# A change to a kernel

A Trainium2 kernel in raw Bass. Each change is traced through the code before it is run; then its result is given, and at the end why.

## The inputs

From the reference program:

~~~python
kernel_name = 'mk_sandwich_d2_jaxref_r8_5852d9'
~~~

The reference program's inputs, by name, type and shape:

~~~text
L0_attn_x: float32 [4, 512, 256]
L0_attn_Wq: float32 [256, 2048]
L0_attn_Wk: float32 [256, 2048]
L0_attn_Wv: float32 [256, 2048]
L0_attn_Wo: float32 [2048, 256]
L0_attn_betas: float32 [1, 16, 1, 128]
L0_ffn_router_w: float32 [8, 256]
L0_ffn_w_gate_up: float32 [8, 256, 1024]
L0_ffn_w_down: float32 [8, 512, 256]
L0_ffn_shared_gate_up: float32 [256, 1024]
L0_ffn_shared_down: float32 [512, 256]
L1_attn_Wq: float32 [256, 256]
L1_attn_Wk: float32 [256, 256]
L1_attn_Wv: float32 [256, 256]
L1_attn_Wo: float32 [256, 256]
L1_ffn_weight: float32 [256, 256]
L1_ffn_scale_weight: float32 [256]
L1_ffn_bias: float32 [256]
~~~

## The kernel

This version passes the check below. Parts that the changes do not touch are left out, as marked.

~~~python
from contextlib import ExitStack
import concourse.bass as bass
from concourse import mybir
P = 128
B, S, D = 4, 512, 256
H, DK, SEG = 16, 128, 64
NSEG = S // SEG
NJ = S // P
NT = B * NJ
DC = D // P
MEM = DK + 1
EPS = 1e-5
# ... lines 13 to 18 stand in the diff
MASKED = -1e30
ALU = mybir.AluOpType
ACT = mybir.ActivationFunctionType
AX = mybir.AxisListType
F32 = mybir.dt.float32
ds = bass.ds
# ... lines 25 to 29 left out
def plan_banks():
# ... lines 31 to 46 left out
    used, turn, bank = [0] * 4, {}, {}
    for n in range(-1, H + 1):
        for at, name in enumerate(full):
            kind = name[0]
# ... lines 51 to 61 left out
class Body:
# ... lines 63 to 65 left out
        self.par = first % 2
# ... lines 67 to 69 left out
    def count(self, per_body, c=0):
# ... lines 71 to 79 left out
def sandwich(nc, dram, out):
    with ExitStack() as ctx:
# ... lines 82 to 85 left out
        def sems(name, n):
            return [sem(f"{name}{i}") for i in range(n)]
# ... lines 88 to 90 left out
        ident = sb("ident", [P, P])
# ... lines 92 to 94 left out
        stats = sb("stats", [P, NT, 6])
# ... lines 96 to 98 left out
        minushalf = sb("minushalf", [P, NJ])
# ... lines 100 to 106 left out
        Y = sb("Y", [P, H, D])
# ... lines 108 to 139 left out
        x1 = carve(NT, D)
        wgu = carve(E + 1, DC, 2 * F)
        wdn = carve(E + 1, FC, D)
        shared = carve(NT, D)
# ... lines 144 to 148 left out
        yj = carve(2, D)
# ... lines 150 to 160 left out
        before = carve(NT, E)
# ... lines 162 to 175 left out
        lnst = carve(4, 6)
        lnm = carve(LNS * 4, 2)
        lnv = carve(LNS * 4)
        lnr = carve(LNS * 4)
# ... lines 180 to 187 left out
        x3 = carve(2, NJ, D)
        xn3 = carve(2, NJ, D)
# ... lines 190 to 194 left out
        lnout = carve(2, NJ, D)
# ... lines 196 to 198 left out
        x2_d = nc.dram_tensor("residual", [B * S, D], F32).ap()
# ... lines 200 to 226 left out
        mem_copied = sems("mem_copied", 2)
        read_done = sems("read_done", 2)
        rden_ready = sems("rden_ready", 2)
        fromm_ready = sems("fromm_ready", 2)
        delta_ready = sems("delta_ready", 2)
# ... lines 232 to 241 left out
        experts_loaded = sem("experts_loaded")
        post_consts = sem("post_consts")
        ln_step = sem("ln_step")
        ln_var = sem("ln_var")
        ln_rstd = sem("ln_rstd")
        x1_ready = sem("x1_ready")
# ... lines 248 to 250 left out
        xrow_ready = sem("xrow_ready")
        x_turned = sem("x_turned")
        xj_copied = sem("xj_copied")
        x_used = sem("x_used")
# ... lines 255 to 266 left out
        down_done = sem("down_done")
        y_out = sem("y_out")
        x2_stored = sem("x2_stored")
        xn2_ready = sem("xn2_ready")
        x2_turned = sem("x2_turned")
        x2T_copied = sem("x2T_copied")
        o_done = sem("o_done")
        o_used = sem("o_used")
        x3_ready = sem("x3_ready")
        xn3_ready = sem("xn3_ready")
        t3_done = sem("t3_done")
        x3T_copied = sem("x3T_copied")
        f_done = sem("f_done")
        f_used = sem("f_used")
        x4_ready = sem("x4_ready")
        kv_step = sem("kv_step")
# ... lines 283 to 289 stand in the diff
        vh_done = sems("vh_done", 2)
        x4_stored = sems("x4_stored", 2)
        by_head = "b (i h r) d -> h (b i) r d"
        x_h = dram["L0_attn_x"].rearrange(by_head, h=H, r=4)
        x2_h = x2_d.rearrange("(g h r) d -> h g r d", h=H, r=4)
# ... lines 295 to 301 stand in the diff
        def sigma_places(m, b, qk):
            pairs = sqk[:, m, b].rearrange("p s c -> p (s c)").rearrange("p (j x) -> p j x", j=NJ)
            if qk:
                return pairs[:, :, SEG:3 * SEG]
# ... lines 306 to 309 left out
        def bodies(eng, body):
            body(Body(-1))
            body(Body(0))
            with eng.Fori(0, (H - 2) // 2) as turn:
# ... lines 314 to 318 left out
        def _(sp):
            for b in range(B):
                sp.dma_start(xin[:, b], x_v[b]).then_inc(loaded_x[b], 16)
            sp.wait_ge(consts, 12)
            xs_t = xs_d.rearrange("(t p) d -> p t d", p=P)
            sp.dma_start(xs_t[:, 0:NT], Y[:]).then_inc(xs_zeroed, 16)
            sp.dma_start(xs_t[:, NT:JOBS], Y[:, 0:JOBS - NT]).then_inc(xs_zeroed, 16)
            sp.dma_start(braw, beta_v.partition_broadcast(P)).then_inc(loaded_beta, 16)
            def load_w(g, par):
                for c in range(3):
                    sp.dma_start(wqkv[:, par, c], w_v[c][:, :, ds(g * DK, DK)]).then_inc(w_loaded[par], 16)
            load_w(0, 0)
            load_w(1, 1)
            sp.dma_start(wo, wo_v).then_inc(wo_loaded, 16)
            def load_next(g, par):
                sp.wait_ge(proj_done, g - 1)
# ... lines 335 to 338 left out
            sp.wait_ge(attn_done, 1)
            for t in range(NT):
                sp.dma_start(x1[:, t], x_h[t]).then_inc(x1_loaded[t // 4], 16)
            sp.dma_start(rwraw[0:E, :], dram["L0_ffn_router_w"]).then_inc(small_loaded, 16)
            sp.dma_start(bias, dram["L1_ffn_bias"].partition_broadcast(P)).then_inc(small_loaded, 16)
            with nc.allow_non_contiguous_dma("256 numbers"):
                sp.dma_start(wscale, dram["L1_ffn_scale_weight"].rearrange("(c p) -> p c", p=P)).then_inc(small_loaded, 16)
            for w, name in enumerate(["L1_attn_Wq", "L1_attn_Wk", "L1_attn_Wv", "L1_attn_Wo", "L1_ffn_weight"]):
                sp.dma_start(l1raw[:, w], dram[name].rearrange("(c p) n -> p c n", p=P)).then_inc(l1_loaded, 16)
            sp.dma_start(wgu[:, E], dram["L0_ffn_shared_gate_up"].rearrange("(c p) n -> p c n", p=P)).then_inc(shared_loaded, 16)
            sp.dma_start(wdn[:, E], dram["L0_ffn_shared_down"].rearrange("(c p) n -> p c n", p=P)).then_inc(shared_loaded, 16)
            for e in range(E):
                sp.dma_start(wgu[:, e], dram["L0_ffn_w_gate_up"][e].rearrange("(c p) n -> p c n", p=P)).then_inc(experts_loaded, 16)
                sp.dma_start(wdn[:, e], dram["L0_ffn_w_down"][e].rearrange("(c p) n -> p c n", p=P)).then_inc(experts_loaded, 16)
            sp.wait_ge(xs_scattered, 16 * NT)
            def load_rows(j, par):
                sp.wait_ge(x_turned, j + ROUTED - 1)
                sp.dma_start(xrow[:, par], xs_d[ds(j * P, P), :]).then_inc(xs_loaded[par], 16)
            with sp.Fori(0, JOBS // 2) as pair:
# ... lines 358 to 366 stand in the diff
            out_v = out.rearrange("b (j p) d -> b p j d", p=P)
            for b in range(2):
                sp.dma_start(x2n[:, b], x2_v[b]).then_inc(x2n_loaded[b], 16)
            for b in range(B):
                sp.wait_ge(x4_ready, b + 1)
                sp.dma_start(out_v[b], x4[:, b % 2]).then_inc(x4_stored[b % 2], 16)
                if b + 2 < B:
                    sp.dma_start(x2n[:, b % 2], x2_v[b + 2]).then_inc(x2n_loaded[b % 2], 16)
            for par in range(2):
                sp.wait_ge(x4_stored[par], 16 * (B // 2))
        @block.gpsimd
        def _(pool):
            pool.memset(ident[:], 0.0).then_inc(consts, 1)
# ... lines 380 to 382 left out
            pool.memset(minushalf[:], -0.5).then_inc(consts, 1)
            pool.memset(delta[:], 1.0).then_inc(consts, 1)
            pool.memset(Y[:], 0.0).then_inc(consts, 1)
# ... lines 386 to 396 left out
            for b in range(B):
                pool.wait_ge(x_var, b + 1)
                pool.tensor_tensor(rstd[:, b * NJ:(b + 1) * NJ], vareps[:, b * NJ:(b + 1) * NJ], minushalf[:],
                                   ALU.pow).then_inc(x_rstd, 1)
            def body(n):
                if not n.heads_on:
                    return
                for b in range(B):
                    for qk in range(2):
                        t = 2 * b + qk
                        pool.wait_ge(raw_ready, n.count(2 * B, 2 * B + t + 1))
                        if n.first >= 0 or t >= 2:
                            pool.wait_ge(sigma_done, n.count(2 * B, 2 * B + t - 1))
                        pool.tensor_tensor(plus1[:, t % 2], raw[:, qk, b], seed_r[:, 0, DK:MEM].to_broadcast([P, S]),
                                           ALU.add).then_inc(plus1_done, 1)
# ... lines 412 to 418 left out
            pool.iota(jobi.bitcast(mybir.dt.int32), [[1, JOBS + 1]], base=0, channel_multiplier=0).then_inc(post_consts, 1)
            pool.wait_ge(post_consts, 5)
            pool.tensor_copy(down8, chosen[:, 0:E].bitcast(mybir.dt.int32)).then_inc(post_consts, 1)
            pool.tensor_copy(jobno, jobi.bitcast(mybir.dt.int32)).then_inc(post_consts, 1)
# ... lines 423 to 433 stand in the diff
                pool.wait_ge(xs_ready, t + 1)
# ... lines 435 to 441 stand in the diff
                store_y(pair * 2 + 1, 1)
            store_y(JOBS - 1, 0)
            pool.wait_ge(y_stored[0], 16 * ((JOBS + 1) // 2))
            pool.wait_ge(y_stored[1], 16 * (JOBS // 2))
# ... lines 446 to 453 stand in the diff
            for b in range(B):
                dve.wait_ge(loaded_x[b], 16)
                for j in range(NJ):
                    dve.bn_stats(stats[:, b * NJ + j], xin[:, b, j]).then_inc(x_stats, 1)
                for j in range(NJ):
                    t = b * NJ + j
                    dve.wait_ge(x_stats, NJ * 2 * b + j + 1)
                    dve.bn_aggr(mv[:, t], stats[:, t]).then_inc(x_stats, 1)
                dve.wait_ge(x_stats, NJ * 2 * (b + 1))
                dve.tensor_scalar(vareps[:, b * NJ:(b + 1) * NJ], mv[:, b * NJ:(b + 1) * NJ, 1], EPS, None,
                                  ALU.add).then_inc(x_var, 1)
            for b in range(B):
                dve.wait_ge(x_rstd, b + 1)
                for j in range(NJ):
                    t = b * NJ + j
                    dve.tensor_scalar(xnorm[:, b, j], xin[:, b, j], mv[:, t, 0:1], rstd[:, t:t + 1],
                                      ALU.subtract, ALU.mult).then_inc(x_normed, 1)
            dve.wait_ge(beta_e, 1)
            dve.tensor_scalar(b1, b1, 1.0, None, ALU.add).then_inc(beta_step, 1)
# ... lines 473 to 476 left out
            def combine(n, j, back):
# ... lines 478 to 480 left out
                for r in range(2):
                    dve.wait_ge(fromm_ready[r], n.count(NSEG, 2 * j + 2 - NSEG * back))
                dve.wait_ge(rinv_ready, n.count(B, B - B * back))
# ... lines 484 to 491 left out
            def deltas(n, i):
                o, k = own(i), own(i + 1)
                for r in range(2):
                    dve.wait_ge(read_done[r], n.count(NSEG, i + 1))
# ... lines 496 to 498 left out
                    dve.wait_ge(rden_ready[r], n.count(NSEG, i + 1))
# ... lines 500 to 505 left out
            def scores_shift(n, b):
# ... lines 507 to 509 left out
                dve.tensor_tensor(sm[:, b % 2], w, mask[:].unsqueeze(1).to_broadcast([P, NJ, SEG]),
                                  ALU.add).then_inc(freed[n.BANK[name]], 1)
                dve.wait_ge(freed[n.BANK[name]], n.turn(name) + 1)
                dve.tensor_reduce(rowmax[:, b % 2], sm[:, b % 2], AX.X, ALU.max).then_inc(max_ready, 1)
                dve.wait_ge(max_ready, n.count(B, B + b + 1))
                dve.tensor_tensor(sm[:, b % 2], sm[:, b % 2],
                                  rowmax[:, b % 2].unsqueeze(2).to_broadcast([P, NJ, SEG]),
                                  ALU.subtract).then_inc(score_shifted, 1)
            def row_sums(n, b):
                dve.wait_ge(probs_ready, n.count(B, B + b + 1))
                dve.tensor_reduce(rowsum[:, b], pbd[:, b], AX.X, ALU.add).then_inc(sum_ready, 1)
                dve.wait_ge(sum_ready, n.count(B, B + b + 1))
                dve.reciprocal(rinv[:, 1 - n.par, b], rowsum[:, b]).then_inc(rinv_ready, 1)
            def values(n, b):
# ... lines 524 to 527 left out
                dve.tensor_tensor(vb[:, 1 - n.par, b], w, bB[:, ds(g * P, P)].unsqueeze(1).to_broadcast([P, NJ, P]),
                                  ALU.mult).then_inc(vb_ready, 1)
                dve.wait_ge(vb_ready, n.count(B, B + b + 1))
                dve.tensor_tensor(v1[:, 1 - n.par, b], w, vb[:, 1 - n.par, b], ALU.subtract).then_inc(freed[n.BANK[name]], 1)
            def sigmas(n, b):
                for qk in range(2):
# ... lines 534 to 536 left out
                    dve.wait_ge(plus1_done, n.count(2 * B, 2 * B + t + 1))
# ... lines 538 to 542 left out
            def body(n):
                for i in range(NSEG):
                    if i % 2 == 0:
                        if i == 0 and n.tail:
                            combine(n, NJ - 1, 1)
                        elif i and n.chain:
# ... lines 549 to 558 left out
                        if n.heads_on and SUM_AT[b] == i:
                            row_sums(n, b)
                    for b in range(B):
                        if n.heads_on and QK_AT[b] == i:
# ... lines 563 to 605 stand in the diff
            dve.wait_ge(small_loaded, 48)
            for c in range(DC):
                dve.tensor_scalar(l1raw[:, 4, c], l1raw[:, 4, c], wscale[:, c:c + 1], None, ALU.mult).then_inc(wscaled, 1)
            def norm_row(u, t, par):
                if not (isinstance(u, int) and u < 2):
                    dve.wait_ge(x_turned, u - 1)
                dve.tensor_scalar(xrow[:, par], x1[:, ds(t, 1)].rearrange("p a d -> p (a d)"),
                                  lnm[:, ds(t + 4 * NJ, 1), 0], lnr[:, ds(t + 4 * NJ, 1)],
                                  ALU.subtract, ALU.mult).then_inc(xrow_ready, 1)
            def top(t, par):
                dve.wait_ge(x_used, t + 1)
                dve.tensor_copy(logit[:, ds(t, 1)].rearrange("p a e -> p (a e)"),
                                mflat[par][:, 0:E]).then_inc(logit_copied, 1)
            norm_row(0, 0, 0)
            for t in range(2):
                norm_row(t + 1, t + 1, (t + 1) % 2)
                top(t, t % 2)
            with dve.Fori(1, NT // 2 - 1) as pair:
# ... lines 624 to 662 left out
            chain(dve.tensor_tensor_scan(ends, ones[:, 0:E], tilesf, 0.0, ALU.mult, ALU.add))
            chain(dve.tensor_tensor(starts, ends, tilesf, ALU.subtract))
            chain(dve.tensor_scalar(starts, starts, float(P), None, ALU.mult))
            chain(dve.tensor_tensor(running, running, wide(starts, NT, 2), ALU.add))
            chain(dve.tensor_tensor(before, mflat[0][:, 0:NT * E].rearrange("p (t e) -> p t e", e=E),
                                    running.rearrange("p e t -> p t e"), ALU.add))
            chain(dve.tensor_tensor(before, before, onehot, ALU.mult))
            chain(dve.tensor_reduce(posf, before, AX.X, ALU.add))
            chain(dve.tensor_copy(posi, posf))
            for t in range(NT):
                dve.tensor_scalar(Y[:, t], x1[:, t], lnm[:, 4 * NJ + t, 0:1], gate[:, t:t + 1],
                                  ALU.subtract, ALU.mult).then_inc(xs_ready, 1)
            chain(dve.tensor_tensor(later, jobno.unsqueeze(2).to_broadcast([P, JOBS + 1, E]), wide(ends, JOBS + 1, 1),
                                    ALU.is_ge))
            chain(dve.tensor_reduce(jobe, later, AX.X, ALU.add))
            chain(dve.tensor_scalar(jobi.bitcast(mybir.dt.int32), jobe, float(E - 1), None, ALU.min))
            def hidden(n, par):
# ... lines 680 to 705 stand in the diff
                dve.wait_ge(qkv_done[e], 3 * b + 3)
                qb, kb, vbk = (work[0:3] if e == 0 else [work[3], flat[0], flat[1]])
                dve.tensor_tensor(kv[:, e], kbuf[:, e], vbk[:, 0:S], ALU.mult).then_inc(kv_step, 1)
                dve.wait_ge(kv_step, 2 * (2 * b + e) + 1)
                dve.tensor_tensor_scan(kvt[:, e], ones[:, 0:1].to_broadcast([P, S]), kv[:, e], 0.0,
                                       ALU.mult, ALU.add).then_inc(kv_step, 1)
                dve.wait_ge(kv_step, 2 * (2 * b + e) + 2)
                dve.scalar_tensor_tensor(out=vh[:, b % 2, e], in0=kvt[:, e], scalar=DENOM, in1=qb[:, 0:S],
                                         op0=ALU.mult, op1=ALU.mult).then_inc(vh_done[e], 1)
            running_sums(0, 0)
            running_sums(0, 1)
# ... lines 717 to 744 stand in the diff
                for jj in range(2):
                    dve.wait_ge(f_done, 2 * b + jj + 1)
# ... lines 747 to 754 stand in the diff
                dve.tensor_tensor(x4[:, m], lnout[:, m], x3[:, m], ALU.add).then_inc(x4_ready, 1)
        @block.scalar
        def _(act):
            act.wait_ge(loaded_beta, 16)
            act.activation(b1, braw, ACT.Exp, scale=-1.0).then_inc(beta_e, 1)
            for b in range(B):
                for c in range(DC):
                    g = b * DC + c
                    act.wait_ge(xT_written[g % 4], g // 4 + 1)
                    act.copy(xT[:, c, b], work[g % 4][:]).then_inc(xT_copied, 1)
            act.wait_ge(consts, 12)
            def copy_out(n, name, dst):
# ... lines 767 to 771 left out
                act.copy(dst, w).then_inc(freed[k], 1)
            def project_copies(n, b):
                for qk in range(2):
# ... lines 775 to 777 left out
                    act.copy(raw[:, qk, b], work[k][:]).then_inc(raw_ready, 1)
                    act.activation(sigma_places(1 - n.par, b, qk), like(work[k][:], qk), ACT.Exp)\
                        .then_inc(freed[k], 1)
            def from_memory(n, i):
                o = own(i)
                for r in range(2):
                    act.wait_ge(rden_ready[r], n.count(NSEG, i + 1))
# ... lines 785 to 789 left out
            def mem_copy(n, i):
                for r in range(2):
                    act.wait_ge(mem_written[r], n.count(NSEG, i + 2))
                    act.copy(mem[:, 2 * r:2 * r + 2, 0:MEM], memp[r][:, :, 0:MEM]).then_inc(mem_copied[r], 1)
            def body(n):
                m = 1 - n.par
                for i in range(NSEG):
# ... lines 797 to 820 left out
                    for b in range(B):
                        if n.heads_on and SC_AT[b] == i:
                            act.wait_ge(score_shifted, n.count(B, B + b + 1))
# ... lines 824 to 833 left out
            act.copy(rowmax[:, 0], rowmax[:, 1]).then_inc(attn_done, 1)
            act.wait_ge(attn_done, 1)
            for w in range(5):
                act.wait_ge(l1_turned, w + 1)
                to = wqkvT[:, w] if w < 3 else wofT[:, w - 3]
                act.copy(to.rearrange("p c d -> p (c d)"), work[w % 4][:]).then_inc(l1_copied, 1)
            act.wait_ge(l1_turned, 6)
            act.copy(rwT.rearrange("p c e -> p (c e)"), work[1][:, 0:DC * E]).then_inc(l1_copied, 1)
            def row_turned(u, par):
                act.wait_ge(x_turned, u + 1)
                if not (isinstance(u, int) and u < 2):
                    act.wait_ge(x_used, u - 1)
                act.copy(xj[:, par], flat[par][:, 0:D]).then_inc(xj_copied, 1)
            for u in range(2):
                row_turned(u, u % 2)
            with act.Fori(1, NT // 2) as pair:
                for par in range(2):
                    row_turned(pair * 2 + par, par)
            row_turned(SHARED, 0)
            act.wait_ge(top_done, 1)
            act.activation(gate, toplogit, ACT.Exp, scale=-1.0).then_inc(gate_exp, 1)
            def silu(n, par):
                act.wait_ge(x_used, n + NT + 1)
                act.activation(sgate[:, par], work[2 * par][:], ACT.Silu).then_inc(silu_done, 1)
# ... lines 858 to 891 stand in the diff
            with act.Fori(1, (JOBS - 1) // 2 - 1) as pair:
# ... lines 893 to 913 stand in the diff
            keys(0, 0)
            keys(0, 1)
            for b in range(B):
                if b + 1 < B:
                    keys(b + 1, 0)
                for jj in range(2):
                    act.wait_ge(t3_done, 2 * b + jj + 1)
                    act.copy(x3T[:, b % 2, 2 * jj:2 * jj + 2].rearrange("p j d -> p (j d)"),
                             mflat[jj][:, 0:2 * D]).then_inc(x3T_copied, 1)
# ... lines 923 to 925 left out
        def _(pe):
            pe.wait_ge(consts, 12)
            for b in range(B):
                pe.wait_ge(x_normed, NJ * (b + 1))
                for c in range(DC):
                    g = b * DC + c
# ... lines 932 to 936 left out
            pe.wait_ge(xT_copied, DC * B)
# ... lines 938 to 946 left out
            def project_qk(n, b):
                m = 1 - n.par
                for qk in range(2):
                    w, done = into(n, ("qk"[qk], b))
# ... lines 951 to 954 left out
                    ins.then_inc(done, 1)
# ... lines 956 to 958 left out
            def project_v(n, b):
                m = 1 - n.par
                w, done = into(n, ("V", b))
# ... lines 962 to 965 left out
                ins.then_inc(done, 1)
            def turn_keys(n, b):
                m = 1 - n.par
                pe.wait_ge(sigma_done, n.count(2 * B, 2 * B + 2 * b + 2))
                w, done = into(n, ("sk", b))
# ... lines 971 to 974 left out
            def scores(n, b):
                consumed(n, ("k", b))
                w, done = into(n, ("sc", b))
# ... lines 978 to 982 left out
            def turn_probs(n, b):
                pe.wait_ge(probs_ready, n.count(B, B + b + 1))
                w, done = into(n, ("PT", b))
# ... lines 986 to 990 left out
            def probs_values(n, j):
                w, done = into(n, ("PV", j))
# ... lines 993 to 995 left out
            def turn_att(n, j, back):
                pe.wait_ge(att_ready, n.count(NJ, j + 1 - NJ * back))
                consumed(n, ("PV", j), back)
                w, done = into(n, ("attT", j))
# ... lines 1000 to 1002 left out
            def project_out(n):
# ... lines 1004 to 1006 left out
                w, done = into(n, ("Wo",))
# ... lines 1008 to 1066 left out
            for w in range(5):
                if w == 4:
                    pe.wait_ge(wscaled, DC)
                    pe.wait_ge(l1_copied, 1)
                for c in range(DC):
                    for r in range(DC):
                        ins = pe.transpose(work[w % 4][:, c * D + r * P:c * D + (r + 1) * P],
                                           l1raw[:, w, r, c * P:(c + 1) * P], ident[:])
# ... lines 1075 to 1077 left out
            for c in range(DC):
                ins = pe.transpose(work[1][:, c * E:(c + 1) * E], rwraw[0:E, c * P:(c + 1) * P], ident[0:E, 0:E])
            ins.then_inc(l1_turned, 1)
            pe.wait_ge(l1_copied, 6)
            def turn_row(u, par):
                if not (isinstance(u, int) and u < 2):
                    pe.wait_ge(xj_copied, u - 1)
                for c in range(DC):
# ... lines 1086 to 1092 stand in the diff
                if not (isinstance(t, int) and t < 2):
                    pe.wait_ge(logit_copied, t - 1)
                for c in range(DC):
                    ins = pe.matmul(mflat[par][:, 0:E], xj[:, par, c * P:(c + 1) * P], rwT[:, c], start=(c == 0),
                                    stop=(c == DC - 1))
                ins.then_inc(x_used, 1)
            turn_norm(0, 0)
            for t in range(2):
                turn_norm(t + 1, (t + 1) % 2)
                logits(t, t % 2)
            with pe.Fori(1, NT // 2 - 1) as pair:
                for par in range(2):
                    turn_norm(pair * 2 + (par + 1), 1 - par)
                    logits(pair * 2 + par, par)
            for t in range(NT - 2, NT):
                turn_norm(t + 1, (t + 1) % 2)
                logits(t, t % 2)
            def gate_up(n, par, e):
                pe.wait_ge(xj_copied, n + NT + 1)
                if not (isinstance(n, int) and n < 2):
                    pe.wait_ge(h_ready, n - 1)
                for half in range(2):
                    for c in range(DC):
                        ins = pe.matmul(work[2 * par + half][:], xj[:, par, c * P:(c + 1) * P],
                                        wgu[:, e, c, half * F:(half + 1) * F] if isinstance(e, int) else
                                        wgu_flat[:, ds(e * (DC * 2 * F) + (c * 2 * F + half * F), F)],
                                        start=(c == 0), stop=(c == DC - 1))
                ins.then_inc(x_used, 1)
            def turn_hidden(n, par):
                pe.wait_ge(h_ready, n + 1)
                if not (isinstance(n, int) and n == 0):
                    pe.wait_ge(hT_copied, n)
                for k in range(FC):
                    ins = pe.transpose(mflat[0][:, k * P:(k + 1) * P], hrow[:, par, k * P:(k + 1) * P], ident[:])
                ins.then_inc(hT_turned, 1)
            def down(n, par, e):
                pe.wait_ge(hT_copied, n + 1)
                if not (isinstance(n, int) and n == 0):
                    pe.wait_ge(y_out, n)
                for k in range(FC):
                    ins = pe.matmul(mflat[1][:, 0:D], hcol[:, par, k * P:(k + 1) * P],
                                    wdn[:, e, k] if isinstance(e, int) else
                                    wdn_flat[:, ds(e * (FC * D) + k * D, D)],
                                    start=(k == 0), stop=(k == FC - 1))
                ins.then_inc(down_done, 1)
# ... lines 1138 to 1140 left out
            gate_up(0, 0, E)
            turn_norm(SHARED + 1, 1)
# ... lines 1143 to 1145 left out
            pe.matmul(mflat[0][:, 0:NT * E], tri, hot, start=True, stop=True).then_inc(ranks_done, 1)
            pe.matmul(mflat[1][:, 0:NT * E], ones, hot, start=True, stop=True).then_inc(ranks_done, 1)
            pe.wait_ge(xs_ready, 1)
            def shared_tile(n, par):
                turn_hidden(n - 1, par)
                gate_up(n, 1 - par, E)
                down(n - 1, par, E)
# ... lines 1153 to 1201 stand in the diff
                    pe.wait_ge(vh_done[e], b)
                for w in (1, 2, 0):
                    for c in range(DC):
                        ins = pe.matmul(banks[w][:, 0:S], wqkvT[:, w, c, e * P:(e + 1) * P],
                                        x2T[:, c, b * S:(b + 1) * S], start=(c == 0), stop=(c == DC - 1))
                    ins.then_inc(qkv_done[e], 1)
            pe.wait_ge(x2T_copied, NT)
            project(0, 0)
            project(0, 1)
            pe.wait_ge(y_out, NT + JOBS)
            for b in range(B):
                m = b % 2
                for e in range(2):
                    pe.wait_ge(vh_done[e], b + 1)
                for jj in range(2):
                    if b:
                        pe.wait_ge(f_used, 2 * b)
                    for x in range(2):
                        for e in range(2):
                            j = 2 * jj + x
                            ins = pe.matmul(mflat[jj][:, x * D:(x + 1) * D], vh[:, m, e, j * P:(j + 1) * P], wofT[:, 0, e],
# ... lines 1223 to 1226 left out
                for jj in range(2):
                    pe.wait_ge(xn3_ready, NJ * b + 2 * jj + 2)
                    pe.wait_ge(o_used, NJ * b + 2 * jj + 2)
# ... lines 1230 to 1262 left out
~~~

## The check

Each version is built for the chip and then run in the instruction-level simulator with its race detector on. The run must end, and the outputs must be finite and agree with the reference within bounds. A version can fail by a data race, a semaphore race, a deadlock, NaN or inf, wrong values, a read of memory that it has not written, or a refusal by the build. The simulator fills memory that was never written with NaN and refuses most reads of bytes that still belong to an earlier tile.

## Change 1, to the kernel above

~~~diff
--- before.py
+++ after.py
@@ -13,6 +13,9 @@
 E, F = 8, 512
 FC = F // P
 JOBS = NT + E - 1
+EARLY = NT // 2
+LATE = EARLY + JOBS
+NJOBS = NT + JOBS
 LNS = 4 * NJ + 3 * B
 DENOM = float(D) ** 0.5 / S
 SCALE = float(DK) ** -0.5
@@ -283,7 +286,7 @@
         x1_loaded = sems("x1_loaded", NJ)
         xs_loaded = sems("xs_loaded", 2)
         y_stored = sems("y_stored", 2)
-        y_gathered = sems("y_gathered", NJ)
+        y_gathered = sems("y_gathered", NT // 2)
         x2n_loaded = sems("x2n_loaded", 2)
         k_copied = sems("k_copied", 2)
         qkv_done = sems("qkv_done", 2)
@@ -295,7 +298,16 @@
         flat = [readp[r][:].rearrange("p a c -> p (a c)") for r in range(2)]
         mflat = [memp[r][:].rearrange("p a c -> p (a c)") for r in range(2)]
         posi = pos.bitcast(mybir.dt.uint32)
-        SHARED, ROUTED = NT, 2 * NT
+        SHARED, ROUTED = NT, NT + EARLY
+        X2_LAG = 4
+        def late_groups():
+            for i in range(NT // 2 + 1):
+                if i:
+                    yield "x2", i - 1
+                if i < NT // 2:
+                    yield "moe", i
+        def slot(kind, p):
+            return {"moe": 2 * NT, "x2": 3 * NT}[kind] + 2 * p
         block = ctx.enter_context(nc.Block())
         def own(i):
             return slice(SEG * (i % 2), SEG * (i % 2) + SEG)
@@ -358,9 +370,9 @@
                 load_rows(pair * 2, 0)
                 load_rows(pair * 2 + 1, 1)
             load_rows(JOBS - 1, 0)
-            for g in range(NJ):
-                sp.wait_ge(x1_ready, NJ + g + 1)
-                for t in range(4 * g, 4 * g + 4):
+            for p in range(NT // 2):
+                sp.wait_ge(x1_ready, NJ + p + 1)
+                for t in (2 * p, 2 * p + 1):
                     sp.dma_start(x2_h[t], x1[:, t]).then_inc(x2_stored, 16)
             sp.wait_ge(x2_stored, 16 * NT)
             x2_v = x2_d.rearrange("(b j p) d -> b p j d", j=NJ, p=P)
@@ -423,11 +435,12 @@
             pool.memset(resets[:, :, 0], 0.0).then_inc(post_consts, 1)
             pool.affine_select(out=tri, in_=tri, compare_op=ALU.is_ge, fill=0.0, base=-1,
                                pattern=[[1, P]], channel_multiplier=-1).then_inc(post_consts, 1)
-            def rstds(k):
-                pool.wait_ge(ln_var, k + 1)
-                pool.tensor_tensor(lnr[:, 4 * k:4 * k + 4], lnv[:, 4 * k:4 * k + 4], minushalf[:],
-                                   ALU.pow).then_inc(ln_rstd, 1)
-            for k in range(2 * NJ):
+            groups = [0]
+            def rstds(k, n=4):
+                groups[0] += 1
+                pool.wait_ge(ln_var, groups[0])
+                pool.tensor_tensor(lnr[:, k:k + n], lnv[:, k:k + n], minushalf[:, 0:n], ALU.pow).then_inc(ln_rstd, 1)
+            for k in range(0, 2 * NT, 4):
                 rstds(k)
             pool.wait_ge(xs_zeroed, 32)
             for t in range(NT):
@@ -435,7 +448,7 @@
                 pool.indirect_dma_start(out=xs_d, out_offset=bass.IndirectOffsetOnAxis(posi[:, t:t + 1], 0),
                                         in_=Y[:, t], in_offset=None).then_inc(xs_scattered, 16)
             def store_y(j, par):
-                pool.wait_ge(y_out, j + NT + 1)
+                pool.wait_ge(y_out, j + EARLY + 1)
                 pool.dma_start(ys_d[ds(j * P, P), :], yj[:, par]).then_inc(y_stored[par], 16)
             with pool.Fori(0, JOBS // 2) as pair:
                 store_y(pair * 2, 0)
@@ -446,8 +459,10 @@
             for t in range(NT):
                 pool.indirect_dma_start(out=Y[:, t], out_offset=None, in_=ys_d,
                                         in_offset=bass.IndirectOffsetOnAxis(posi[:, t:t + 1], 0))\
-                    .then_inc(y_gathered[t // 4], 16)
-            for k in range(2 * NJ, LNS):
+                    .then_inc(y_gathered[t // 2], 16)
+            for kind, p in late_groups():
+                rstds(slot(kind, p), 2)
+            for k in range(4 * NT, 4 * LNS, 4):
                 rstds(k)
         @block.vector
         def _(dve):
@@ -563,43 +578,43 @@
                             sigmas(n, b)
             bodies(dve, body)
             dve.wait_ge(attn_done, 1)
-            done = [0, 0]
+            done = [0, 0, 0]
             def step(ins):
                 done[0] += 1
                 ins.then_inc(ln_step, 1)
-            def ln_stats(tiles):
-                k = done[1]
-                for x in range(4):
+            def ln_stats(tiles, k=None, n=4):
+                if k is None:
+                    k = done[2]
+                    done[2] += n
+                for x in range(n):
                     step(dve.bn_stats(lnst[:, x], tiles[:, x]))
-                for x in range(4):
-                    dve.wait_ge(ln_step, done[0] - 3)
-                    step(dve.bn_aggr(lnm[:, 4 * k + x], lnst[:, x]))
+                for x in range(n):
+                    dve.wait_ge(ln_step, done[0] - n + 1)
+                    step(dve.bn_aggr(lnm[:, k + x], lnst[:, x]))
                 dve.wait_ge(ln_step, done[0])
-                dve.tensor_scalar(lnv[:, 4 * k:4 * k + 4], lnm[:, 4 * k:4 * k + 4, 1], EPS, None,
-                                  ALU.add).then_inc(ln_var, 1)
+                dve.tensor_scalar(lnv[:, k:k + n], lnm[:, k:k + n, 1], EPS, None, ALU.add).then_inc(ln_var, 1)
                 done[1] += 1
-            def ln_apply(to, tiles, k, signal=None):
-                dve.wait_ge(ln_rstd, k + 1)
-                for x in range(4):
-                    ins = dve.tensor_scalar(to[:, x], tiles[:, x], lnm[:, 4 * k + x, 0:1],
-                                            lnr[:, 4 * k + x:4 * k + x + 1], ALU.subtract, ALU.mult)
+                return k, done[1]
+            def ln_apply(to, tiles, stats, signal=None, n=4):
+                k, count = stats
+                dve.wait_ge(ln_rstd, count)
+                for x in range(n):
+                    ins = dve.tensor_scalar(to[:, x], tiles[:, x], lnm[:, k + x, 0:1],
+                                            lnr[:, k + x:k + x + 1], ALU.subtract, ALU.mult)
                     if signal is not None:
                         ins.then_inc(signal, 1)
-                    elif x == 3:
+                    elif x == n - 1:
                         step(ins)
             def group(a, g):
                 return a[:, 4 * g:4 * g + 4]
-            def residual(g, k):
-                ln_apply(group(Y, g), group(Y, g), k)
+            of_y = [ln_stats(group(Y, g)) for g in range(NJ)]
+            for g in range(NJ):
+                dve.wait_ge(x1_loaded[g], 64)
+                ln_apply(group(Y, g), group(Y, g), of_y[g])
                 dve.wait_ge(ln_step, done[0])
                 dve.tensor_tensor(group(x1, g), group(x1, g), group(Y, g), ALU.add).then_inc(x1_ready, 1)
-                dve.wait_ge(x1_ready, k % NJ + 1 + (NJ if k >= 2 * NJ else 0))
+                dve.wait_ge(x1_ready, g + 1)
                 ln_stats(group(x1, g))
-            for g in range(NJ):
-                ln_stats(group(Y, g))
-            for g in range(NJ):
-                dve.wait_ge(x1_loaded[g], 64)
-                residual(g, g)
             dve.wait_ge(ln_rstd, 2 * NJ)
             dve.wait_ge(post_consts, 9)
             dve.wait_ge(l1_loaded, 16 * 5)
@@ -680,26 +695,48 @@
                 dve.wait_ge(silu_done, n + 1)
                 dve.tensor_tensor(hrow[:, par], sgate[:, par], work[2 * par + 1][:], ALU.mult).then_inc(h_ready, 1)
             hidden(0, 0)
-            with dve.Fori(0, (NT - 2) // 2) as pair:
+            with dve.Fori(0, (EARLY - 2) // 2) as pair:
                 for par in range(2):
                     n = pair * 2 + (par + 1)
                     norm_row(n + (SHARED + 1), n + 1, par)
                     hidden(n, 1 - par)
-            hidden(NT - 1, 1)
+            hidden(EARLY - 1, 1)
             with dve.Fori(0, JOBS // 2) as pair:
                 for par in range(2):
-                    hidden(pair * 2 + (NT + par), par)
-            hidden(NT + JOBS - 1, 0)
-            dve.wait_ge(y_out, NT)
-            for g in range(NJ):
-                dve.wait_ge(y_gathered[g], 64)
-                step(dve.tensor_tensor(group(Y, g), group(Y, g), group(shared, g), ALU.add))
+                    hidden(pair * 2 + (EARLY + par), par)
+            norm_row(SHARED + LATE, EARLY, LATE % 2)
+            hidden(LATE - 1, 0)
+            def two(a, p):
+                return a[:, 2 * p:2 * p + 2]
+            stats_of = {}
+            def moe_sum(p):
+                dve.wait_ge(y_gathered[p], 32)
+                dve.wait_ge(y_out, 2 * p + 2 if 2 * p < EARLY else 2 * p + 2 + JOBS)
+                step(dve.tensor_tensor(two(Y, p), two(Y, p), two(shared, p), ALU.add))
                 dve.wait_ge(ln_step, done[0])
-                ln_stats(group(Y, g))
-            for g in range(NJ):
-                residual(g, 2 * NJ + g)
-            for g in range(NJ):
-                ln_apply(group(Y, g), group(x1, g), 3 * NJ + g, xn2_ready)
+                stats_of["moe", p] = ln_stats(two(Y, p), slot("moe", p), 2)
+            def make_x2(p):
+                ln_apply(two(Y, p), two(Y, p), stats_of["moe", p], n=2)
+                dve.wait_ge(ln_step, done[0])
+                dve.tensor_tensor(two(x1, p), two(x1, p), two(Y, p), ALU.add).then_inc(x1_ready, 1)
+                dve.wait_ge(x1_ready, NJ + p + 1)
+                stats_of["x2", p] = ln_stats(two(x1, p), slot("x2", p), 2)
+            def norm_x2(p):
+                ln_apply(two(Y, p), two(x1, p), stats_of["x2", p], xn2_ready, 2)
+            def x2_work(i):
+                for lag, what in ((2, norm_x2), (1, make_x2), (0, moe_sum)):
+                    if 0 <= i - lag < NT // 2:
+                        what(i - lag)
+            for t in range(EARLY, NT):
+                n = t + JOBS
+                if t + 1 < NT:
+                    norm_row(SHARED + n + 1, t + 1, (n + 1) % 2)
+                hidden(n, n % 2)
+                if t > EARLY:
+                    x2_work(t - EARLY - 1)
+            for i in range(NT - EARLY - 1, NT // 2 + 2):
+                x2_work(i)
+            done[2] = 4 * NT
             def running_sums(b, e):
                 c = 3 * (2 * b + e)
                 dve.wait_ge(k_copied[e], b + 1)
@@ -717,28 +754,27 @@
             for b in range(B):
                 m = b % 2
                 pair = lambda jj: mflat[jj][:, 0:2 * D].rearrange("p (x d) -> p x d", x=2)
-                k = done[1]
+                k = done[2]
                 for x in range(NJ):
                     if x % 2 == 0:
                         dve.wait_ge(o_done, 2 * b + x // 2 + 1)
                     step(dve.bn_stats(lnst[:, x], pair(x // 2)[:, x % 2]))
                 for x in range(NJ):
                     dve.wait_ge(ln_step, done[0] - 3)
-                    step(dve.bn_aggr(lnm[:, 4 * k + x], lnst[:, x]))
+                    step(dve.bn_aggr(lnm[:, k + x], lnst[:, x]))
                 dve.wait_ge(ln_step, done[0])
-                dve.tensor_scalar(lnv[:, 4 * k:4 * k + 4], lnm[:, 4 * k:4 * k + 4, 1], EPS, None,
-                                  ALU.add).then_inc(ln_var, 1)
+                dve.tensor_scalar(lnv[:, k:k + 4], lnm[:, k:k + 4, 1], EPS, None, ALU.add).then_inc(ln_var, 1)
                 done[1] += 1
-                dve.wait_ge(ln_rstd, k + 1)
+                done[2] += 4
+                dve.wait_ge(ln_rstd, done[1])
                 for x in range(NJ):
-                    dve.tensor_scalar(lnout[:, m, x], pair(x // 2)[:, x % 2], lnm[:, 4 * k + x, 0:1],
-                                      lnr[:, 4 * k + x:4 * k + x + 1], ALU.subtract, ALU.mult).then_inc(o_used, 1)
+                    dve.tensor_scalar(lnout[:, m, x], pair(x // 2)[:, x % 2], lnm[:, k + x, 0:1],
+                                      lnr[:, k + x:k + x + 1], ALU.subtract, ALU.mult).then_inc(o_used, 1)
                 dve.wait_ge(o_used, NJ * (b + 1))
                 dve.wait_ge(x2n_loaded[m], 16 * (b // 2 + 1))
                 dve.tensor_tensor(x3[:, m], lnout[:, m], x2n[:, m], ALU.add).then_inc(x3_ready, 1)
                 dve.wait_ge(x3_ready, b + 1)
-                ln_stats(x3[:, m])
-                ln_apply(xn3[:, m], x3[:, m], k + 1, xn3_ready)
+                ln_apply(xn3[:, m], x3[:, m], ln_stats(x3[:, m]), xn3_ready)
                 if b + 1 < B:
                     running_sums(b + 1, 0)
                     running_sums(b + 1, 1)
@@ -747,8 +783,7 @@
                     dve.tensor_tensor(lnout[:, m, 2 * jj:2 * jj + 2], pair(jj), bias.unsqueeze(1).to_broadcast([P, 2, D]),
                                       ALU.add).then_inc(f_used, 1)
                 dve.wait_ge(f_used, 2 * b + 2)
-                ln_stats(lnout[:, m])
-                ln_apply(lnout[:, m], lnout[:, m], k + 2)
+                ln_apply(lnout[:, m], lnout[:, m], ln_stats(lnout[:, m]))
                 dve.wait_ge(ln_step, done[0])
                 if b >= 2:
                     dve.wait_ge(x4_stored[m], 16 * (b // 2))
@@ -858,34 +893,33 @@
             def turned_hidden(n, par):
                 act.wait_ge(hT_turned, n + 1)
                 act.copy(hcol[:, par], mflat[0][:, 0:F]).then_inc(hT_copied, 1)
-            def give_shared(n):
+            def give_shared(n, t):
                 act.wait_ge(down_done, n + 1)
-                act.copy(shared[:, ds(n, 1)].rearrange("p a d -> p (a d)"), mflat[1][:, 0:D]).then_inc(y_out, 1)
+                act.copy(shared[:, ds(t, 1)].rearrange("p a d -> p (a d)"), mflat[1][:, 0:D]).then_inc(y_out, 1)
             row_turned(SHARED + 1, 1)
             silu(0, 0)
-            with act.Fori(0, (NT - 2) // 2) as pair:
+            with act.Fori(0, (EARLY - 2) // 2) as pair:
                 for par in range(2):
                     n = pair * 2 + (par + 1)
                     turned_hidden(n - 1, par)
                     silu(n, 1 - par)
-                    give_shared(n - 1)
+                    give_shared(n - 1, n - 1)
                     row_turned(n + (SHARED + 1), par)
-            turned_hidden(NT - 2, 0)
-            silu(NT - 1, 1)
-            give_shared(NT - 2)
-            turned_hidden(NT - 1, 1)
-            give_shared(NT - 1)
-            row_turned(ROUTED, 0)
-            row_turned(ROUTED + 1, 1)
-            silu(NT, 0)
+            for n in (EARLY - 1, EARLY):
+                turned_hidden(n - 1, (n - 1) % 2)
+                silu(n, n % 2)
+                give_shared(n - 1, n - 1)
+                row_turned(n + SHARED + 1, (n + 1) % 2)
+            def give_routed(j, par, stored):
+                act.wait_ge(down_done, j + (EARLY + 1))
+                if stored is not None:
+                    act.wait_ge(y_stored[par], stored)
+                act.copy(yj[:, par], mflat[1][:, 0:D]).then_inc(y_out, 1)
             def routed_tile(pair, par):
-                n = pair * 2 + (NT + par + 1)
+                n = pair * 2 + (EARLY + par + 1)
                 turned_hidden(n - 1, par)
                 silu(n, 1 - par)
-                act.wait_ge(down_done, n)
-                if not isinstance(pair, int):
-                    act.wait_ge(y_stored[par], pair * 16)
-                act.copy(yj[:, par], mflat[1][:, 0:D]).then_inc(y_out, 1)
+                give_routed(pair * 2 + par, par, None if isinstance(pair, int) else pair * 16)
                 row_turned(n + (SHARED + 1), par)
             for par in range(2):
                 routed_tile(0, par)
@@ -893,21 +927,29 @@
                 for par in range(2):
                     routed_tile(pair, par)
             for j in range(JOBS - 2, JOBS + 1):
-                n = NT + j
-                par = (j - 1) % 2
-                turned_hidden(n - 1, par)
-                if j < JOBS:
-                    silu(n, 1 - par)
-                act.wait_ge(down_done, n)
-                act.wait_ge(y_stored[par], 16 * ((j - 1) // 2))
-                act.copy(yj[:, par], mflat[1][:, 0:D]).then_inc(y_out, 1)
-                if j + 1 < JOBS:
-                    row_turned(n + SHARED + 1, par)
+                n = EARLY + j
+                turned_hidden(n - 1, (n - 1) % 2)
+                silu(n, n % 2)
+                give_routed(j - 1, (j - 1) % 2, 16 * ((j - 1) // 2))
+                row_turned(n + SHARED + 1, (n + 1) % 2)
             x2T_v = x2T.rearrange("p c (g t r) -> p t c g r", t=NT, r=4)
-            for t in range(NT):
-                act.wait_ge(x2_turned, t + 1)
-                act.copy(x2T_v[:, t], flat[t % 2][:, 0:D].rearrange("p (c g r) -> p c g r", c=DC, r=4))\
-                    .then_inc(x2T_copied, 1)
+            def copy_x2T(p):
+                for t in (2 * p, 2 * p + 1):
+                    act.wait_ge(x2_turned, t + 1)
+                    act.copy(x2T_v[:, t], flat[t % 2][:, D:2 * D].rearrange("p (c g r) -> p c g r", c=DC, r=4))\
+                        .then_inc(x2T_copied, 1)
+            for t in range(EARLY + 1, NT + 1):
+                n = t + JOBS
+                turned_hidden(n - 1, (n - 1) % 2)
+                if t < NT:
+                    silu(n, n % 2)
+                give_shared(n - 1, t - 1)
+                if t + 1 < NT:
+                    row_turned(n + SHARED + 1, (n + 1) % 2)
+                if t - EARLY >= X2_LAG:
+                    copy_x2T(t - EARLY - X2_LAG)
+            for p in range(NT - EARLY - X2_LAG + 1, NT // 2):
+                copy_x2T(p)
             def keys(b, e):
                 act.wait_ge(qkv_done[e], 3 * b + 1)
                 act.copy(kbuf[:, e], (work[1] if e == 0 else flat[0])[:, 0:S]).then_inc(k_copied[e], 1)
@@ -1086,7 +1128,7 @@
                     ins = pe.transpose(flat[par][:, c * P:(c + 1) * P], xrow[:, par, c * P:(c + 1) * P], ident[:])
                 ins.then_inc(x_turned, 1)
             def turn_norm(u, par):
-                pe.wait_ge(xrow_ready, u + 1)
+                pe.wait_ge(xrow_ready, u + 1 - JOBS if isinstance(u, int) and u >= SHARED + LATE else u + 1)
                 turn_row(u, par)
             def logits(t, par):
                 pe.wait_ge(xj_copied, t + 1)
@@ -1153,49 +1195,61 @@
                 turn_norm(n + (SHARED + 1), par)
             for par in range(2):
                 shared_tile(par + 1, par)
-            with pe.Fori(1, (NT - 2) // 2) as pair:
+            with pe.Fori(1, (EARLY - 2) // 2) as pair:
                 for par in range(2):
                     shared_tile(pair * 2 + (par + 1), par)
-            turn_hidden(NT - 2, 0)
-            gate_up(NT - 1, 1, E)
-            down(NT - 2, 0, E)
-            turn_hidden(NT - 1, 1)
-            down(NT - 1, 1, E)
-            pe.wait_ge(experts_loaded, 32 * E)
             jobi_i = jobi.bitcast(mybir.dt.int32)
             def expert(j):
                 return pe.value_load(jobi_i[0:1, ds(j, 1)], min_val=0, max_val=E - 1)
-            def turn_sorted(j, par):
-                pe.wait_ge(xs_loaded[par], loads(j))
+            def turn_sorted(j, par, loads):
+                pe.wait_ge(xs_loaded[par], loads)
                 turn_row(j + ROUTED, par)
-            loads = lambda j: 16 * (j // 2 + 1)
-            turn_sorted(0, 0)
-            turn_sorted(1, 1)
-            gate_up(NT, 0, expert(0))
+            turn_hidden(EARLY - 2, 0)
+            gate_up(EARLY - 1, 1, E)
+            down(EARLY - 2, 0, E)
+            turn_sorted(0, 0, 16)
+            pe.wait_ge(experts_loaded, 32 * E)
+            turn_hidden(EARLY - 1, 1)
+            gate_up(EARLY, 0, expert(0))
+            down(EARLY - 1, 1, E)
+            turn_sorted(1, 1, 16)
             with pe.Fori(0, (JOBS - 1) // 2 - 1) as pair:
                 for par in range(2):
                     j = pair * 2 + (par + 1)
-                    turn_hidden(j + (NT - 1), par)
-                    gate_up(j + NT, 1 - par, expert(j))
-                    down(j + (NT - 1), par, expert(j - 1))
-                    pe.wait_ge(xs_loaded[par], pair * 16 + 32)
-                    turn_row(j + (ROUTED + 1), par)
+                    turn_hidden(j + (EARLY - 1), par)
+                    gate_up(j + EARLY, 1 - par, expert(j))
+                    down(j + (EARLY - 1), par, expert(j - 1))
+                    turn_sorted(j + 1, par, pair * 16 + 32)
             for j in range(JOBS - 2, JOBS + 1):
-                par = (j - 1) % 2
-                turn_hidden(j + NT - 1, par)
-                if j < JOBS:
-                    gate_up(j + NT, 1 - par, expert(j))
-                down(j + NT - 1, par, expert(j - 1))
+                n = EARLY + j
+                turn_hidden(n - 1, (n - 1) % 2)
+                gate_up(n, n % 2, expert(j) if j < JOBS else E)
+                down(n - 1, (n - 1) % 2, expert(j - 1))
                 if j + 1 < JOBS:
-                    turn_sorted(j + 1, par)
-            pe.wait_ge(xj_copied, 2 * NT + JOBS)
-            for t in range(NT):
-                pe.wait_ge(xn2_ready, t + 1)
-                if t >= 2:
-                    pe.wait_ge(x2T_copied, t - 1)
-                for c in range(DC):
-                    ins = pe.transpose(flat[t % 2][:, c * P:(c + 1) * P], Y[:, t, c * P:(c + 1) * P], ident[:])
-                ins.then_inc(x2_turned, 1)
+                    turn_sorted(j + 1, (j + 1) % 2, 16 * ((j + 1) // 2 + 1))
+                else:
+                    turn_norm(n + SHARED + 1, (n + 1) % 2)
+            def turn_x2(p):
+                for t in (2 * p, 2 * p + 1):
+                    pe.wait_ge(xn2_ready, t + 1)
+                    if t >= 2:
+                        pe.wait_ge(x2T_copied, t - 1)
+                    for c in range(DC):
+                        ins = pe.transpose(flat[t % 2][:, (DC + c) * P:(DC + c + 1) * P], Y[:, t, c * P:(c + 1) * P],
+                                           ident[:])
+                    ins.then_inc(x2_turned, 1)
+            for t in range(EARLY + 1, NT + 1):
+                n = t + JOBS
+                turn_hidden(n - 1, (n - 1) % 2)
+                if t < NT:
+                    gate_up(n, n % 2, E)
+                down(n - 1, (n - 1) % 2, E)
+                if t + 1 < NT:
+                    turn_norm(n + SHARED + 1, (n + 1) % 2)
+                if t - EARLY >= X2_LAG:
+                    turn_x2(t - EARLY - X2_LAG)
+            for p in range(NT - EARLY - X2_LAG + 1, NT // 2):
+                turn_x2(p)
             def project(b, e):
                 banks = [work[0], work[1], work[2]] if e == 0 else [work[3], flat[0], flat[1]]
                 if b:
~~~

### Trace

1. Hunks in order.
 - Constants: EARLY=8, LATE=31, NJOBS=39 (NT=16, JOBS=23).
 - `y_gathered` grows to 8 semaphores; ROUTED=24; X2_LAG=4; `late_groups` and `slot` are added.
 - sp stores x2 per pair of tiles, on `x1_ready`.
 - Pool: `rstds` takes a column and a width; `store_y` waits on `y_out` j+9; gathers signal per pair.
 - DVE: `ln_stats` and `ln_apply` take slots; 8 shared tiles, 23 routed jobs, then 8 late shared tiles interleaved with x2 work on Y, x1 and shared.
 - ACT: the same job order; `copy_x2T` reads `flat[t % 2][:, D:2 * D]`.
 - PE: the same job order; `turn_x2` writes columns D to 2D of `flat[t % 2]`; `turn_norm` waits on `xrow_ready`, less JOBS for late rows.

2. Do the statistics slots fit and match? The y and x1 groups take columns 0 to 31. "moe" takes 32+2p, up to 47, and "x2" takes 48+2p, up to 63. `done[2] = 64`, plus 12 groups of 4, ends at 112 = 4*LNS. Pool produces moe0, x2 0, moe1, ..., x2 6, moe7, x2 7. DVE's `x2_work(i)` runs norm(i-2), make(i-1), sum(i), so its statistics come as moe0, x2 0, moe1, and so on. `ln_apply` waits for its own group number, and the two sequences agree. With n=2, the first aggregation waits for `done[0] - 1`, which is the first bn_stats.

3. Row buffers. DVE's early rows reach u=23, giving `xrow_ready` 24. `load_rows(0)` waits for `x_turned` 23, so row 22 (par 0) is turned. Middle, j=10: it waits for 33, so row 32 is turned. Last, j=22, u=46, par 0: it waits for 45, so row 44 is turned. `norm_row(47, 8, 1)` waits for `x_turned` 46, which frees row 45's buffer. `norm_row(48, 9, 0)` waits for 47, which frees row 46's. PE's `turn_norm(47)` waits for 48-23=25, the first late row. Row 54 waits for 32 = 24+8. These counts close.

4. Sorted loads. In the loop, job j+1 = pair*2+par+2 waits for 16*pair+32 on `xs_loaded[par]`. For pair 0, par 0 that is job 2, the second load of par 0. The last loop trip (pair 9, par 1) is job 21 at 176, the eleventh load of par 1. Job 22 waits for 192 on par 0, the twelfth. Correct.

5. Job counts. `gate_up(8)` waits for `xj_copied` 25, which is row 24. ACT copies rows 24 and 25 in its n=7 and n=8 trips, after `x_used` u-1. `y_out` is 1..8 early, 9..31 routed, 32..39 late. `store_y(j)` waits for j+9. `give_routed(20)` waits for 160 on par 0, where ten stores precede it. `moe_sum(4)` waits for 33, which covers shared tiles 8 and 9. `moe_sum(7)` waits for 39. Each index fits.

6. Is jobi ready when PE now loads expert(0) earlier? `turn_hidden(7)` waits for `h_ready` 8, and DVE issues `hidden` after the chain that writes jobi. The `experts_loaded` wait still precedes `gate_up(EARLY, 0, expert(0))`.

7. Y and x1 reuse. `moe_sum` waits for `y_gathered[p]` at the full 32 of its two DMAs. `make_x2` writes x1 pair p. Late `norm_row` reads x1[8..15], and pair 4 is written at t=14, after `norm_row`'s wait for `x_turned` 53, which PE raises behind its `xrow_ready` waits, so the reads of rows 8 and 9 are known complete. sp's store waits for `x1_ready` 4+p+1. `norm_x2` overwrites Y only after the matching x1 add was waited for.

8. Can the interleave deadlock? PE at t=12 needs `xn2_ready` 1 and 2. DVE gives them in `x2_work(2)` at t=11, after `hidden(34)`. `moe_sum(5)` at DVE t=14 needs `y_out` 35, from ACT t=12. `moe_sum(6)` at t=15 needs 37, from ACT t=14. PE t=14 needs norm_x2(2), made at DVE t=13. PE covers pairs 0..4 in the loop and 5..7 after it, as ACT does. No cycle appears.

9. The new PSUM use. `flat[0]` holds 512 fp32 columns (it also serves a `0:S` projection), so it is one 2 KiB bank. Row transposes use columns 0 to 255 and x2 transposes use 256 to 511 of the same bank and the same partitions. The bytes are disjoint, but the Trainium skill's PSUM page says a TensorE write and a ScalarE read in one bank and quadrant collide even at disjoint columns, so ordering must be per bank.

10. Question: does `turn_x2` wait for ACT's row copy? Take t=12, n=35. PE runs `turn_norm(52, 0)`, writing `flat[0][:, 0:D]` and raising `x_turned` to 53. It then runs `turn_x2(0)`: `pe.wait_ge(xn2_ready, t + 1)` needs 1, and tile 0 has no `x2T_copied` wait, before it transposes into `flat[0]` columns 256 and up. ACT at t=12 runs `row_turned(52, 0)`: `x_turned` 53, `x_used` 51, then `act.copy(xj[:, par], flat[par][:, 0:D])`. PE waits for no `xj_copied` of 53 between them; the wait inside `turn_row` was only 51. `xn2_ready` comes from DVE after `hidden(34)`, with no dependence on the copy of row 52. Nothing orders the ACT read of bank flat[0] against the PE write.

11. Could an earlier wait cover it by accident? PE's `down(34)` waited for `hT_copied` 35 and `y_out` 34, both before ACT's `row_turned(52)`. `norm_x2(0)` directly follows `hidden(34)`, which PE had already consumed, while PE spends `gate_up(35)` and `down(34)` before reaching the transposes. `xn2_ready` is therefore likely met, and the write then starts just as `x_turned` releases the copy. The overlap is likely as well as permitted.

12. Other trips. At t=13, row 53 is in `flat[1]`; tile 3 goes to `flat[1]` after `x2T_copied` 2, reached at ACT t=12, before the row 53 copy. It is exposed too. At t=14, row 54 and tile 4 share `flat[0]`; tile 4 waits for `x2T_copied` 3, from ACT t=13. Same gap. The reverse direction is closed: PE's next `turn_norm` follows `down`, whose `hT_copied` wait comes after `copy_x2T` in ACT order.

13. The removed `pe.wait_ge(xj_copied, 2 * NT + JOBS)` kept x2 transposes behind all row copies; no new wait replaces it. The placement of x2T in the carved space is in left-out lines and cannot be judged.

14. Weighing: counts, slots and job order close. The one open place is the shared bank, first met at t=12 between `turn_x2(0)` and the copy of row 52. The forecast is a race report for a PSUM bank conflict; the remaining doubt is whether the check works per bank or per byte.

Verdict before the run: it fails with a data race (chance of passing: 36 in 100).

### Result

The version failed with a data race.

~~~text
PsumBankConflict: PSUM bank conflict (core 0): Activation READ(readp0) and the earlier PE WRITE(readp0) both use PSUM bank 4, partitions 0-31, and nothing orders them: the earlier instruction is PE instruction #4172 and engine Activation is only synchronized with PE instructions through #4170.
Prior Instruction I-5999 :  PE Matmult out=[dt.float32@readp0_set+384:[[512, 128], [1, 128]]] in=[dt.float32@ident_set:[[128, 128], [1, 128]], dt.float32@Y_set+128:[[4096, 128], [1, 128]]] start_tensor_calc=True stop_tensor_calc=True is_transpose=True tile_size=(128, 128) tile_position=(0, 0)  update:S[x2_turned]++1
Current Instruction I-3565 : ACT TensorCopy wait:S[x_used]>=51 out=[dt.float32@arena_set+36352:[[45568, 128], [1, 256]]] in=[dt.float32@readp0_set:[[512, 128], [1, 256]]]  update:S[xj_copied]++1
~~~

## Trying a fix

Step 10 found this: the message's Activation read of `readp0` is the `xj` copy of row 52, whose wait is `x_used` 51, and the PE write at `readp0_set+384` is tile 0's second transpose in `turn_x2(0)`. Step 12's trips need the same wait.

~~~diff
--- before.py
+++ after.py
@@ -1248,4 +1248,5 @@
                     turn_norm(n + SHARED + 1, (n + 1) % 2)
                 if t - EARLY >= X2_LAG:
+                    pe.wait_ge(xj_copied, min(n + SHARED + 2, SHARED + NJOBS))
                     turn_x2(t - EARLY - X2_LAG)
             for p in range(NT - EARLY - X2_LAG + 1, NT // 2):
~~~

At t = 12, 13 and 14 the wait asks for 53, 54 and 55, the copies of rows 52, 53 and 54; afterwards `min` holds it at 55, the total. ACT reaches each copy before `copy_x2T`, needing only `gate_up` and `down` that PE has already issued, so no cycle appears. The remaining risk is a second fault hidden behind the first, most likely x2T's place in the carved space, which left-out lines decide. Chance of passing: 82 in 100.

The patched version passed the check.

The run confirms that waiting for ACT's row copy before `turn_x2` clears the reported conflict and that no other fault shows; the patched version was not run on a chip. This cures the fault. It gives up the overlap of that copy with the x2 transposes; from t=15 the wait adds nothing, since `gate_up(38)` already waited for 55. The forecast's "needing only `gate_up` and `down`" is too narrow: ACT also needs `turn_hidden` and `turn_norm`, likewise issued earlier.

## Why change 1 failed

The original `pe.wait_ge(xj_copied, 2 * NT + JOBS)` protected this, and the change removed it. By the Trainium skill's PSUM page, TensorE and ScalarE in one bank and quadrant collide even at disjoint columns, so a chip would be harmed if they overlap (not run). That page's rule and the message decide the case.

The trace in hindsight. The forecast was right. Step 10 decided it, with step 9's per-bank rule; both hold. The message bears out the bank, the wait for `x_used` 51 and, through its offset into `Y`, tile 0; row 52 follows from that wait. Step 6 leans on the left-out `chain` helper, step 11's timing was an estimate, and step 13 noted left-out placement. The result settles step 14's doubt: the check works per bank. The later trips of step 12 are not named by the message, but follow from the same lines, and the patched version orders them too.

To carry over. When a block that used to follow a wait on all earlier copies is interleaved with them, check each PSUM bank and quadrant it now shares: free columns do not order a TensorE write against another engine's pending read.
